# A change to a kernel

A Trainium2 kernel in raw Bass. Each change is traced through the code before it is run; then its result is given, and at the end why.

## The inputs

The reference program's inputs, by name, type and shape:

~~~text
x: float32 [8192, 128]
adj: float32 [8192, 8192]
L0_gnn_weight: float32 [128, 128]
L1_gnn_W_msg: float32 [128, 128]
L1_gnn_b_msg: float32 [128]
L1_gnn_W_ih: float32 [384, 128]
L1_gnn_W_hh: float32 [384, 128]
L1_gnn_b_ih: float32 [384]
L1_gnn_b_hh: float32 [384]
~~~

## The kernel

This version passes the check below. Parts that the changes do not touch are left out, as marked.

~~~python
import concourse.bass as bass
from concourse import mybir
from contextlib import ExitStack
def gnn_resnorm_kernel(nc, adj_blocks, x_t, x, w0, wmsg_t, b_msg, wih_t, whh_t, b_ih, b_hh, out):
    f32, f32r = mybir.dt.float32, mybir.dt.float32r
    ALU, ACT = mybir.AluOpType, mybir.ActivationFunctionType
    D = 128
    N = x.shape[0]
    W = 512
    NT = N // W
    KC = W // 128
    LN_EPS, DEG_EPS = 1e-5, 1e-6
    NP, NU, WP = N // 1024, 32, 1024
    BAND = (0, 2)
    LATE = 3
    SELF_PANELS = 2
    def kept_unit(P, j):
        return j // 4 == P or (P in BAND and j // 4 == P + 1)
    def early_unit(P, j):
        return j // 4 < P or kept_unit(P, j)
    def early(i, k):
        return early_unit(i // 2, 2 * k)
    def stage_products(P):
        return [(R, j) for R in range(P, NP) for j in range(4 * P - 4, 4 * P)] if P else []
    def stage_units(P):
        mult = stage_products(P)
        kept = [(P, j) for j in range(NU) if kept_unit(P, j)]
        far = [(P, j) for j in range(4 * P, NU) if not kept_unit(P, j)]
        head, tail = mult[:max(0, len(mult) - LATE)], mult[max(0, len(mult) - LATE):]
        mixed = sorted([((q + 0.5) / len(head), 0, t) for q, t in enumerate(head)] +
                       [((q + 0.5) / len(far), 1, t) for q, t in enumerate(far)])
        body = [t for _, _, t in mixed]
        cut = min(len(body), 14 if P else 24)
        return body[:cut] + kept + body[cut:] + tail
# ... lines 35 to 53 left out
    LANDS, REUSE = 0.93, 0.6
    SUM, SUM_LOW, SUM_FIRST, FOLD = 0.92, 1.0, 0.8, 0.5
    PRODUCT, SELF, DEGREES, SUPPORT, FEATURE, EVICT = 1.38, 0.72, 0.68, 0.72, 1.9, 1.1
# ... lines 57 to 72 left out
    while at_pe < len(pe_work) or at_sum < NT1:
# ... lines 74 to 127 left out
        elif kind == "sum":
            P = stage_of[of]
# ... lines 130 to 155 left out
    NN = len(T2)
# ... lines 157 to 162 left out
    last_row, G, HW = rows3[-1], NT - 1, W // 2
# ... lines 164 to 167 left out
    def normed_row(n, d):
        return next((i for i in rows2 if end2[i] + d == n), None)
    def gru_row(n, d):
        return next((i for i in rows3[:-1] if gru_at[i] + d == n), None)
    def half(h):
        return slice(h * HW, (h + 1) * HW)
    RING2, RING3 = [0, 1, 2, 3], [0, 1, 2, 3, 15, 16]
# ... lines 175 to 188 left out
    NHI = 3
# ... lines 190 to 192 left out
    with ctx:
        def sb(name, shape, dt=f32, at=ctx):
            return at.enter_context(nc.sbuf_tensor(name, shape, dt))
        def sem(name):
            return ctx.enter_context(nc.semaphore(name))
# ... lines 198 to 206 left out
        tall = sb("tall", [128, W])
# ... lines 208 to 216 left out
            msgt = sb("msgt", [128, W], at=s)
        msgl = sb("msgl", [128, W], f32r)
# ... lines 219 to 230 left out
        msgh = sb("msgh", [128, W], f32r)
# ... lines 232 to 236 left out
        def row_sums(R):
            return feat0[:, R * WP // 128:(R + 1) * WP // 128, :].rearrange("p c d -> p (c d)")
# ... lines 239 to 247 left out
        ident = sb("ident", [128, 128])
        w0_s = sb("w0_s", [128, D])
        wmsg_s = sb("wmsg_s", [128, D])
# ... lines 251 to 255 left out
        bmsg_s = sb("bmsg_s", [128, 1])
        bih_s = sb("bih_s", [128, 3])
        bhh_s = sb("bhh_s", [128, 3])
        brz = sb("brz", [128, 2])
        weights = [(wmsg_s[:, :], wmsg_t), (wih_s[:, :], wih_t), (whh_s[:, :], whh_t)]
        biases = [(bih_s[:, :], b_ih), (bhh_s[:, :], b_hh), (bmsg_s[:, :], b_msg)]
        NW = len(weights)
        quad = ctx.enter_context(nc.psum_tensor("quad", [128, KC, W], f32))
        bank = [quad[:, c, :] for c in range(KC)]
        bank += [ctx.enter_context(nc.psum_tensor(f"bank{i}", [128, W], f32)) for i in range(KC, 8)]
# ... lines 266 to 269 left out
        g_hidden, g_input = slice(D, 4 * D), slice(0, 3 * D)
        last_msg_bank = (bank[5], bank[4])
        def slot(s):
            if s < 4:
                return ring[:, s]
            if s < 12:
                return kept[:, s - 4]
            if s < 15:
                return pool3[:, s - 12]
            return more[:, s - 15]
        def raw(s):
            return slot(s).rearrange("p (c r) -> p c r", c=KC)
        def unit(s):
            return slot(s).rearrange("p (u r) -> p u r", u=2)
        def group_bank(g, h):
            return bank[(g + len(groups)) % 2 * 2 + h]
        def low(n):
            s = slot_of2[n]
            return lo[:, s] if s < 4 else more_lo[:, s - 15]
        slot_in = [sem(f"slot_in{s}") for s in range(17)]
        xt_in = sem("xt_in")
        xin_in = [sem(f"xin_in{s}") for s in range(2)]
        stored = [sem(f"stored{s}") for s in range(2)]
        w0_in, biases_in, weights_in = sem("w0_in"), sem("biases_in"), sem("weights_in")
        consts, zeroed = sem("consts"), sem("zeroed")
        fold_done, brz_ready = sem("fold_done"), sem("brz_ready")
        sum_done, csum_ready, deg_done, deg_ready, dinv_ready = (
            sem("sum_done"), sem("csum_ready"), sem("deg_done"), sem("deg_ready"), sem("dinv_ready"))
        supp_done, feat0_ready, prod_done, evicted, seeded, half_done, last_out = (
            sem("supp_done"), sem("feat0_ready"), sem("prod_done"), sem("evicted"), sem("seeded"),
            sem("half_done"), sem("last_out"))
        half_tile = sem("half_tile")
        hi_ready, lo_ready, tile_done = sem("hi_ready"), sem("lo_ready"), sem("tile_done")
        first_done, tall_ready, turned = sem("first_done"), sem("tall_ready"), sem("turned")
        own_ready = sem("own_ready")
        y_ready, stats_ready, var_ready, veps_ready, rstd_ready = (
            sem("y_ready"), sem("stats_ready"), sem("var_ready"), sem("veps_ready"), sem("rstd_ready"))
        x1_ready, x1_hi_ready, x1_whole, spilled = (
            sem("x1_ready"), sem("x1_hi_ready"), sem("x1_whole"), sem("spilled"))
        agg_ready, xsum_ready, x1t_done, x1t_ready, x1t_split = (
            sem("agg_ready"), sem("xsum_ready"), sem("x1t_done"), sem("x1t_ready"), sem("x1t_split"))
        w_hi_ready, w_split, diag_ready, bias_done, bias_ready = (
            sem("w_hi_ready"), sem("w_split"), sem("diag_ready"), sem("bias_done"), sem("bias_ready"))
        wmsg_hi, wmsg_split, agg_hi, agg_split = sem("wmsg_hi"), sem("wmsg_split"), sem("agg_hi"), sem("agg_split")
        gates_seeded, h_done = sem("gates_seeded"), sem("h_done")
        msg_done, msg_ready, msg_split, gates_done, rz_ready = (
            sem("msg_done"), sem("msg_ready"), sem("msg_split"), sem("gates_done"), sem("rz_ready"))
        nmul_done, npre_ready, n_ready = sem("nmul_done"), sem("npre_ready"), sem("n_ready")
        diff_done, new_ready = sem("diff_done"), sem("new_ready")
        out_ready = sem("out_ready")
        halves_done, half_sum, u_done, last_stored = (
            sem("halves_done"), sem("half_sum"), sem("u_done"), sem("last_stored"))
        def group_left(eng, g):
            eng.wait_ge(evicted, g + 1)
        block = ctx.enter_context(nc.Block())
        @block.sync
        def _(sp):
            def load(s, i, k):
                P, Q, rows = i // 2, k // 2, (i % 2) * W
                for h in range(2):
                    src = adj_blocks[P * 8 + (P - Q) % 8, 2 * (k % 2) + h, :, :, rows:rows + W]
                    sp.dma_start(raw(s)[:, 2 * h:2 * h + 2, :], src).then_inc(slot_in[s], 16)
            def load_xt(P):
                if P:
                    sp.wait_ge(supp_done, P)
                sp.dma_start(xt[:, :], x_t[:, P * WP:(P + 1) * WP]).then_inc(xt_in, 16)
            def slot_free1(m):
                sp.wait_ge(sum_done, m + 1)
                if early_unit(*T1[m]):
                    sp.wait_ge(prod_done, product_no[T1[m]])
            for n, (P, j) in enumerate(T1):
                if before1[n] is not None:
                    slot_free1(before1[n])
                s = slot_of1[n]
                sp.dma_start(unit(s), adj_blocks[P * NP + (P - j // 4) % NP, j % 4]).then_inc(slot_in[s], 16)
                if n in xt_after:
                    load_xt(xt_after[n])
            for n, (i, k) in enumerate(T2):
                s = slot_of2[n]
                if before2[n] is not None:
# ... lines 350 to 355 left out
            for h in range(2):
                c = last_row * KC + 2 * h
                sp.wait_ge(out_ready, G + 1 + h)
                sp.dma_start(out_rows[:, c:c + 2, :], y[:, G % 2, 2 * h:2 * h + 2, :]).then_inc(last_stored, 16)
            sp.wait_ge(last_stored, 32)
        @block.tensor
        def _(pe):
            def support(P):
                pe.wait_ge(xt_in, P * 16 + 16)
                if P:
                    pe.wait_ge(feat0_ready, P)
                for c in range(WP // 128):
                    mm = pe.matmul(p_supp[c // KC][:, (c % KC) * D:(c % KC + 1) * D], xt[:, c * 128:(c + 1) * 128],
                                   w0_s[:, :], start=True, stop=True)
                mm.then_inc(supp_done, 1)
            def degrees(P):
                pe.wait_ge(csum_ready, P + 1)
                if P:
                    pe.wait_ge(deg_ready, P)
                for b in range(WP // 128):
                    mm = pe.matmul(p_deg[:, b:b + 1], csum[:, b * 128:(b + 1) * 128], ones[:, :], start=True, stop=True)
                mm.then_inc(deg_done, 1)
# ... lines 378 to 395 left out
            def add_self(P, g, begins):
                for c in range(WP // 128):
                    pe.matmul(group_bank(g, c // KC)[:, c % KC * 128:(c % KC + 1) * 128],
                              feat0[:, P * WP // 128 + c, :], ident[:, :],
                              start=begins and g < NP and c % KC == 0, stop=False, skip_group_check=True)
            pe.wait_ge(consts, 2)
            pe.wait_ge(zeroed, 3)
            pe.wait_ge(w0_in, 16)
            support(0)
            pe.wait_ge(diag_ready, 2)
            pe.matmul(bank[6][:, :], y[:, 1, 0, :], y[:, 0, :, :].rearrange("p q d -> p (q d)"), start=True, stop=True)\
              .then_inc(bias_done, 1)
            def half_product(P, j, h):
                n, g = at1[(P, j)], group_of[(P, j)]
                if h == 1:
                    pe.wait_ge(slot_in[slot_of1[n]], loads1[n] * 16)
                for u in range(2):
                    mm = pe.matmul(group_bank(g, h)[:, :], feat0[:, j * 2 + u, :],
                                   unit(slot_of1[n])[:, u, h * W:(h + 1) * W], start=False,
                                   stop=j == 4 * P + 3 and u == 1, skip_group_check=True)
                if h == 0:
                    mm.then_inc(prod_done, 1)
                elif j == 4 * P + 3:
                    mm.then_inc(half_done, 1)
# ... lines 420 to 435 left out
            def layer(n, stationary, acc, start, stop):
                for c in range(KC):
                    fh, fl = stationary(c)
                    ah, al = hi[:, n % NHI, c, :], low(n)[:, c, :]
                    pe.matmul(acc[:, :], fh, ah, start=start and c == 0, stop=False, skip_group_check=True)
                    pe.matmul(acc[:, :], fh, al, start=False, stop=False, skip_group_check=True)
                    mm = pe.matmul(acc[:, :], fl, ah, start=False, stop=stop and c == KC - 1, skip_group_check=True)
                    if c == 1 and n >= N2:
                        mm.then_inc(half_tile, 1)
                return mm
            def layer0(n):
                i, k = T2[n]
                j = rows2.index(i)
                pe.wait_ge(lo_ready, n + 1)
                if n == start2[i] and j < 2:
                    group_left(pe, len(groups) - 2)
                if n == start2[i] and j >= 2:
                    pe.wait_ge(tall_ready, j - 1)
                layer(n, lambda c: (f0[:, n % 2, c, 0, :], f0[:, n % 2, c, 1, :]), acc0[j % 2],
                      n == start2[i], n == end2[i]).then_inc(first_done, 1)
            def layer1(n):
# ... lines 457 to 468 left out
                if begin and j >= len(rows2) + 2:
                    pe.wait_ge(agg_ready, j - len(rows2) - 1)
                pe.wait_ge(x1_whole, norm_no[k] + 1)
                layer(n, lambda c: (x1s[:, k * KC + c, 0, :], x1s[:, k * KC + c, 1, :]), acc1[j % 2],
                      begin, stop).then_inc(tile_done, 1)
            def turn(i):
                q = norm_no[i]
                if i in whole:
                    pe.wait_ge(last_out, q + 1)
                else:
                    pe.wait_ge(tall_ready, rows2.index(i) + 1)
                if q >= 2:
                    pe.wait_ge(y_ready, q - 1)
                for c in range(KC):
                    of = part[:, i * W + c * 128:i * W + (c + 1) * 128] if i in whole else tall[:, c * 128:(c + 1) * 128]
                    mm = pe.transpose(tr[q % 2][:, c * D:(c + 1) * D], of, ident[:, :])
                mm.then_inc(turned, 1)
            def x1t_step(i):
                g = gru_no[i]
                pe.wait_ge(xsum_ready, g + 1)
                if g:
                    pe.wait_ge(x1t_split, g)
                for c in range(KC):
                    mm = pe.transpose(p_x[:, c * 128:(c + 1) * 128], xin[:, g % 2, c, :], ident[:, :])
                mm.then_inc(x1t_done, 1)
            def message(out, of):
                pe.matmul(out, wmsgh_s[:, :], msgh[:, of], start=True, stop=False, skip_group_check=True)
                pe.matmul(out, wmsgh_s[:, :], msgl[:, of], start=False, stop=False, skip_group_check=True)
                pe.matmul(out, wmsgl_s[:, :], msgh[:, of], start=False, stop=True, skip_group_check=True).then_inc(msg_done, 1)
            def msg_step(i):
                g = gru_no[i]
                pe.wait_ge(agg_split, g + 1)
                if g:
                    pe.wait_ge(msg_ready, 2 * g)
                message(p_msg[:, :], slice(0, W))
            def gates(c, cols, xh, xl, wh, wl, stop):
                of = slice(c * 128, (c + 1) * 128)
                pe.matmul(quad[:, c, cols], xh[:, of], wh[:, :], start=False, stop=False, skip_group_check=True)
                pe.matmul(quad[:, c, cols], xl[:, of], wh[:, :], start=False, stop=False, skip_group_check=True)
                return pe.matmul(quad[:, c, cols], xh[:, of], wl[:, :], start=False, stop=stop, skip_group_check=True)
            def h_step(i):
                g = gru_no[i]
                pe.wait_ge(x1t_split, g + 1)
                if g == 0:
                    pe.wait_ge(w_split, 1)
                for c in range(KC):
                    pe.wait_ge(gates_seeded, KC * g + c + 1)
                    mm = gates(c, g_hidden, x1th, x1tl, whhh_s, whhl_s, False)
                mm.then_inc(h_done, 1)
            def gates_step(i):
                g = gru_no[i]
                pe.wait_ge(msg_split, g + 1)
                for c in range(KC):
                    mm = gates(c, g_input, msgh, msgl, wihh_s, wihl_s, True)
                mm.then_inc(gates_done, 1)
            def last_tile(n, h):
                acc, k = acc1[(len(rows2) + G + h) % 2], T2[n][1]
                pe.wait_ge(lo_ready, n + 1)
                if h == 1:
                    pe.wait_ge(agg_ready, G)
                for c in range(KC):
                    ah, al = hi[:, n % NHI, c, half(h)], low(n)[:, c, half(h)]
                    fh, fl = x1s[:, k * KC + c, 0, :], x1s[:, k * KC + c, 1, :]
                    pe.matmul(acc[:, half(h)], fh, ah, start=h == 1 and n == NN - 2 and c == 0, stop=False,
                              skip_group_check=True)
                    pe.matmul(acc[:, half(h)], fh, al, start=False, stop=False, skip_group_check=True)
                    mm = pe.matmul(acc[:, half(h)], fl, ah, start=False, stop=n == NN - 1 and c == KC - 1,
                                   skip_group_check=True)
                if n == NN - 1:
                    mm.then_inc(halves_done, 1)
            def last_h(h):
                pe.wait_ge(x1t_split, G + 1)
                for c in (2 * h, 2 * h + 1):
                    pe.wait_ge(gates_seeded, KC * G + c + 1)
                    gates(c, g_hidden, x1th, x1tl, whhh_s, whhl_s, False)
            def last_msg(h):
                pe.wait_ge(agg_split, G + 1 + h)
                if h == 0:
                    pe.wait_ge(msg_ready, 2 * G)
                else:
                    pe.wait_ge(x1t_split, G + 1)
                message(last_msg_bank[h][:, half(0)], half(h))
            def last_gates(h):
                pe.wait_ge(msg_split, G + 1 + h)
                for c in (2 * h, 2 * h + 1):
                    mm = gates(c, g_input, msgh, msgl, wihh_s, wihl_s, True)
                mm.then_inc(gates_done, 1)
            turn(whole[1])
            for R, j in burst[last][2:]:
                half_product(R, j, 0)
            layer0(0)
            turn(whole[0])
            layer0(1)
            layer1(0)
            for n in range(1, NN - 2):
                if 2 <= n < N2:
                    layer0(n)
                i = normed_row(n, 1)
                if i is not None:
                    turn(i)
                if n < NN - 2:
                    layer1(n)
                i = gru_row(n, 1)
                if i is not None:
                    x1t_step(i)
                i = gru_row(n, 4)
                if i is not None:
                    msg_step(i)
                i = gru_row(n, 5)
                if i is not None:
                    h_step(i)
                i = gru_row(n, 6)
                if i is not None:
                    gates_step(i)
                if n == NN - 4:
                    x1t_step(last_row)
            last_tile(NN - 2, 0)
            last_tile(NN - 1, 0)
            last_h(0)
            last_msg(0)
            last_h(1)
            last_tile(NN - 2, 1)
            last_gates(0)
            last_tile(NN - 1, 1)
            last_msg(1)
            last_gates(1)
        @block.scalar
        def _(act):
            act.dma_start(w0_s[:, :], w0).then_inc(w0_in, 16)
            for dst, src in biases:
                act.dma_start(dst, src).then_inc(biases_in, 16)
            act.wait_ge(bias_done, 1)
            act.activation(bias4[:, :, :].rearrange("p q d -> p (q d)"), bank[6][:, :], ACT.Copy).then_inc(bias_ready, 1)
            def feature(P):
                t0 = P * WP // 128
                act.wait_ge(deg_done, P + 1)
                act.activation(dege[:, :], p_deg[:, 0:WP // 128], ACT.Copy, bias=DEG_EPS).then_inc(deg_ready, 1)
                act.wait_ge(supp_done, P + 1)
                act.wait_ge(dinv_ready, P + 1)
                for c in range(WP // 128):
                    ins = act.activation(feat0[:, t0 + c, :], p_supp[c // KC][:, (c % KC) * D:(c % KC + 1) * D], ACT.Copy,
                                         scale=dinv[:, t0 + c:t0 + c + 1])
                ins.then_inc(feat0_ready, 1)
            def leave(t):
                g = group_of[t]
                if groups[g][1][-1] != t or g == len(groups) - 1:
                    return
                R = groups[g][0]
                act.wait_ge(prod_done, product_no[t])
                for h in range(2):
                    i = 2 * R + h
                    ins = act.activation(part[:, i * W:(i + 1) * W], group_bank(g, h)[:, :], ACT.Copy)
                ins.then_inc(evicted, 1)
                if NP <= g + 2 < len(groups):
                    seed(g + 2)
            def seed(g):
                R = groups[g][0]
                act.wait_ge(evicted, g - 1)
                for h in range(2):
                    i = 2 * R + h
                    ins = act.activation(group_bank(g, h)[:, :], part[:, i * W:(i + 1) * W], ACT.Copy)
                ins.then_inc(seeded, 1)
            def hi_tile(n):
# ... lines 632 to 638 left out
                else:
                    act.wait_ge(half_tile, n - NHI - N2 + 1)
                    act.activation(hi[:, n % NHI, 0:2], raw(slot_of2[n])[:, 0:2], ACT.Copy)
                    act.wait_ge(tile_done, n - NHI + 1)
                    act.activation(hi[:, n % NHI, 2:4], raw(slot_of2[n])[:, 2:4], ACT.Copy).then_inc(hi_ready, 1)
                    return
                ins = act.activation(hi[:, n % NHI], raw(slot_of2[n]), ACT.Copy)
                if n >= N2:
                    ins.then_inc(hi_ready, 1)
            def hi_f0(n):
                i, k = T2[n]
                if n < N2:
                    if n == 0:
                        act.wait_ge(feat0_ready, NP)
                    if n >= 2:
                        act.wait_ge(first_done, n - 1)
                    act.activation(f0[:, n % 2, :, 0, :], feat0[:, k * KC:(k + 1) * KC, :], ACT.Copy)\
                        .then_inc(hi_ready, 1)
            def x1_hi(i):
                q = norm_no[i]
                act.wait_ge(x1_ready, q + 1)
                act.activation(x1s[:, i * KC:(i + 1) * KC, 0, :], y[:, q % 2], ACT.Copy).then_inc(x1_hi_ready, 1)
            def spill(i):
                j = rows2.index(i)
                act.wait_ge(tile_done, end2[i] + 1)
                act.wait_ge(tall_ready, j + 1)
                act.activation(part[:, i * W:(i + 1) * W], acc1[j % 2][:, :], ACT.Copy).then_inc(spilled, 1)
            def split_weights():
                act.wait_ge(weights_in, NW * 16)
                act.activation(wihh_s[:, 0:D], wih_s[:, 2 * D:3 * D], ACT.Copy)
                act.activation(wihh_s[:, D:2 * D], wih_s[:, 0:D], ACT.Copy)
                act.activation(wihh_s[:, 2 * D:3 * D], wih_s[:, D:2 * D], ACT.Copy, scale=-1.0)
                act.activation(whhh_s[:, 0:D], whh_s[:, 0:D], ACT.Copy)
                act.activation(whhh_s[:, D:2 * D], whh_s[:, D:2 * D], ACT.Copy, scale=-1.0)
                act.activation(whhh_s[:, 2 * D:3 * D], whh_s[:, 2 * D:3 * D], ACT.Copy).then_inc(w_hi_ready, 1)
            def x1t_step(i):
                g = gru_no[i]
                act.wait_ge(x1t_done, g + 1)
                if g:
                    act.wait_ge(h_done, g)
                act.activation(x1th[:, :], p_x[:, :], ACT.Copy).then_inc(x1t_ready, 1)
            def seed_gates(i, c):
                g = gru_no[i]
                if g == 0:
                    act.wait_ge(y_ready, NT)
                    act.wait_ge(bias_ready, 1)
                else:
                    act.wait_ge(npre_ready, g)
                act.activation(quad[:, c, :], bias4[:, :, :].rearrange("p q d -> p (q d)"), ACT.Copy).then_inc(gates_seeded, 1)
            def split_message_weights():
                act.wait_ge(y_ready, NT)
                act.activation(wmsgh_s[:, :], wmsg_s[:, :], ACT.Copy).then_inc(wmsg_hi, 1)
            def agg_step(i):
                g = gru_no[i]
                act.wait_ge(agg_ready, g + 1)
                if g:
                    act.wait_ge(gates_done, g)
                act.activation(msgh[:, :], tall[:, :], ACT.Copy).then_inc(agg_hi, 1)
            def last_agg(h):
                act.wait_ge(agg_ready, G + 1 + h)
                act.wait_ge(gates_done, G)
                act.activation(msgh[:, half(h)], tall[:, half(h)], ACT.Copy).then_inc(agg_hi, 1)
            def msg_step(i):
                g = gru_no[i]
                act.wait_ge(msg_done, g + 1)
                act.activation(msgt[:, :], p_msg[:, :], ACT.Relu, bias=bmsg_s[:, 0:1]).then_inc(msg_ready, 1)
                act.activation(msgh[:, :], p_msg[:, :], ACT.Relu, bias=bmsg_s[:, 0:1]).then_inc(msg_ready, 1)
            def rz_step(i):
                act.wait_ge(gates_done, gru_no[i] + 1)
                act.activation(rz[:, :, :, :].rearrange("p c q d -> p c (q d)"), g_rz, ACT.Sigmoid).then_inc(rz_ready, 1)
            def n_step(i):
                act.wait_ge(npre_ready, gru_no[i] + 1)
                act.activation(gn[:, :, :], gn[:, :, :], ACT.Tanh).then_inc(n_ready, 1)
            def last_relu(h):
                act.wait_ge(msg_done, G + 1 + h)
                act.activation(msgt[:, half(h)], last_msg_bank[h][:, half(0)], ACT.Relu, bias=bmsg_s[:, 0:1])\
                   .then_inc(msg_ready, 1)
                act.activation(msgh[:, half(h)], last_msg_bank[h][:, half(0)], ACT.Relu, bias=bmsg_s[:, 0:1])\
                   .then_inc(msg_ready, 1)
            def last_rz(h):
                own = slice(2 * h, 2 * h + 2)
                act.wait_ge(gates_done, G + 1 + h)
                act.activation(rz[:, own, :, :].rearrange("p c q d -> p c (q d)"), g_rz[:, own, :], ACT.Sigmoid)\
                   .then_inc(rz_ready, 1)
            def last_n(h):
                own = slice(2 * h, 2 * h + 2)
                act.wait_ge(npre_ready, G + 1 + h)
                act.activation(gn[:, own, :], gn[:, own, :], ACT.Tanh).then_inc(n_ready, 1)
            for P in range(NP):
                for t in before_degrees[P]:
                    leave(t)
                feature(P)
# ... lines 731 to 740 left out
            x1_hi(whole[0])
            for n in range(3, NN):
                hi_tile(n)
                hi_f0(n)
# ... lines 745 to 761 left out
                i = gru_row(n, 5)
                if i is not None:
                    x1t_step(i)
                i = gru_row(n, 7)
                if i is not None:
                    msg_step(i)
                i = gru_row(n, 9)
                if i is not None:
                    rz_step(i)
                i = gru_row(n, 11)
                if i is not None:
                    n_step(i)
                if n >= NN - 4:
                    seed_gates(last_row, n - NN + 4)
            x1t_step(last_row)
            last_agg(0)
            last_relu(0)
            last_rz(0)
            last_n(0)
            last_agg(1)
            last_relu(1)
            last_rz(1)
            last_n(1)
        @block.vector
        def _(dve):
            dve.memset(ones[:, :], 1.0).then_inc(zeroed, 1)
            dve.memset(mhalf[:, :], -0.5).then_inc(zeroed, 1)
            dve.memset(eps_ln[:, :, :], LN_EPS).then_inc(zeroed, 1)
            dve.wait_ge(biases_in, 48)
            dve.wait_ge(consts, 2)
            dve.tensor_tensor(brz[:, 0:1], bih_s[:, 0:1], bhh_s[:, 0:1], ALU.add)
            dve.scalar_tensor_tensor(brz[:, 1:2], bih_s[:, 1:2], -1.0, bhh_s[:, 1:2], ALU.mult, ALU.subtract)\
               .then_inc(brz_ready, 1)
            dve.memset(y[:, 1, 0, :], 1.0).then_inc(diag_ready, 1)
            dve.wait_ge(brz_ready, 1)
            for q, b in enumerate((bih_s[:, 2:3], brz[:, 0:1], brz[:, 1:2], bhh_s[:, 2:3])):
                ins = dve.tensor_scalar(y[:, 0, q, :], ident[:, :], b, 1.0, ALU.mult, ALU.mult)
            ins.then_inc(diag_ready, 1)
            def flat(tile):
                return tile.rearrange("p c r -> p (c r)")
            cs = flat(colsum[:, :, :])
            folds = 0
            for P in range(NP):
                own = [t for t in stage_units(P) if t[0] == P]
                for R, j in stage_units(P):
                    n = at1[(R, j)]
                    of = unit(slot_of1[n])
                    if n:
                        dve.wait_ge(sum_done, n)
                    dve.wait_ge(slot_in[slot_of1[n]], loads1[n] * 16)
                    if (R, j) == own[0]:
                        if P:
                            dve.wait_ge(csum_ready, P)
                        if P < 2:
                            dve.tensor_copy(cs, slot(slot_of1[n])).then_inc(sum_done, 1)
                        else:
                            dve.tensor_tensor(colsum[:, 0, :], row_sums(P), of[:, 0, :], ALU.add)
                            dve.tensor_copy(colsum[:, 1, :], of[:, 1, :]).then_inc(sum_done, 1)
                    elif R == P:
                        dve.tensor_tensor(cs, cs, slot(slot_of1[n]), ALU.add).then_inc(sum_done, 1)
                    elif j == 0:
                        dve.tensor_tensor(row_sums(R), of[:, 0, :], of[:, 1, :], ALU.add).then_inc(sum_done, 1)
                    else:
                        dve.tensor_tensor(row_sums(R), row_sums(R), of[:, 0, :], ALU.add).then_inc(fold_done, 1)
                        folds += 1
                        dve.wait_ge(fold_done, folds)
                        dve.tensor_tensor(row_sums(R), row_sums(R), of[:, 1, :], ALU.add).then_inc(sum_done, 1)
                    if n == row_ends[P]:
                        dve.wait_ge(sum_done, n + 1)
                        if P:
                            dve.wait_ge(deg_done, P)
                        else:
                            dve.wait_ge(bias_done, 1)
                        dve.tensor_tensor(csum, colsum[:, 0, :], colsum[:, 1, :], ALU.add).then_inc(csum_ready, 1)
            def split_lo(n):
                i, k = T2[n]
                dve.wait_ge(hi_ready, n + 1)
                ins = dve.tensor_tensor(flat(low(n)), flat(raw(slot_of2[n])), flat(hi[:, n % NHI]).bitcast(f32),
                                        ALU.subtract)
                if n < N2:
                    ins = dve.tensor_tensor(f0[:, n % 2, :, 1, :], feat0[:, k * KC:(k + 1) * KC, :],
                                            f0[:, n % 2, :, 0, :].bitcast(f32), ALU.subtract)
                ins.then_inc(lo_ready, 1)
            def norm_stats(at, src):
                for c in range(KC):
                    ins = dve.bn_stats(stats[:, at % 2, c, :], src(c))
                ins.then_inc(stats_ready, 1)
                dve.wait_ge(stats_ready, at + 1)
                for c in range(KC):
                    ins = dve.bn_aggr(mv[:, at % 2, c, :], stats[:, at % 2, c, :])
                ins.then_inc(var_ready, 1)
            def normalize(at, src, dst):
                dve.wait_ge(rstd_ready, at + 1)
                for c in range(KC):
                    ins = dve.tensor_scalar(dst(c), src(c), mv[:, at % 2, c, 0:1], rstd[:, at % 2, c, :],
                                            ALU.subtract, ALU.mult)
                return ins
            def tall_step(i):
                j = rows2.index(i)
                dve.wait_ge(first_done, end2[i] + 1)
                if norm_no[i] > len(whole):
                    dve.wait_ge(turned, norm_no[i])
                dve.tensor_tensor(tall[:, :], part[:, i * W:(i + 1) * W], acc0[j % 2][:, :], ALU.add)\
                   .then_inc(tall_ready, 1)
            def own_step(i):
                q = norm_no[i]
                dve.wait_ge(xin_in[q % 2], (q // 2) * 16 + 16)
                for c in range(KC):
                    ins = dve.scalar_tensor_tensor(xin[:, q % 2, c, :], feat0[:, i * KC + c, :],
                                                   dinv[:, i * KC + c:i * KC + c + 1], xin[:, q % 2, c, :],
                                                   ALU.mult, ALU.add)
                ins.then_inc(own_ready, 1)
            def row_step(i):
# ... lines 875 to 880 left out
                for c in range(KC):
                    ins = dve.scalar_tensor_tensor(y[:, q % 2, c, :], tr[q % 2][:, c * D:(c + 1) * D],
                                                   dinv[:, i * KC + c:i * KC + c + 1], xin[:, q % 2, c, :],
                                                   ALU.mult, ALU.add)
                ins.then_inc(y_ready, 1)
                dve.wait_ge(y_ready, q + 1)
                norm_stats(q, lambda c: y[:, q % 2, c, :])
            def x1_step(i):
                q = norm_no[i]
                normalize(q, lambda c: y[:, q % 2, c, :], lambda c: y[:, q % 2, c, :]).then_inc(x1_ready, 1)
            def x1_lo(i):
                q = norm_no[i]
                dve.wait_ge(x1_hi_ready, q + 1)
                dve.tensor_tensor(x1s[:, i * KC:(i + 1) * KC, 1, :], y[:, q % 2],
                                  x1s[:, i * KC:(i + 1) * KC, 0, :].bitcast(f32), ALU.subtract).then_inc(x1_whole, 1)
            def agg_step(i):
                g = gru_no[i]
                acc = acc1[(len(rows2) + g) % 2]
                dve.wait_ge(tile_done, end3[i] + 1)
                if g:
                    dve.wait_ge(msg_done, g)
                if i in whole:
                    ins = dve.tensor_copy(tall[:, :], acc[:, :])
                else:
                    dve.wait_ge(spilled, rows2.index(i) + 1)
                    ins = dve.tensor_tensor(tall[:, :], part[:, i * W:(i + 1) * W], acc[:, :], ALU.add)
                ins.then_inc(agg_ready, 1)
            def split_weights():
                dve.wait_ge(w_hi_ready, 1)
                dve.tensor_tensor(wihl_s[:, 0:D], wih_s[:, 2 * D:3 * D], wihh_s[:, 0:D].bitcast(f32), ALU.subtract)
                dve.tensor_tensor(wihl_s[:, D:2 * D], wih_s[:, 0:D], wihh_s[:, D:2 * D].bitcast(f32), ALU.subtract)
                dve.scalar_tensor_tensor(wihl_s[:, 2 * D:3 * D], wih_s[:, D:2 * D], -1.0, wihh_s[:, 2 * D:3 * D].bitcast(f32),
                                         ALU.mult, ALU.subtract)
                dve.tensor_tensor(whhl_s[:, 0:D], whh_s[:, 0:D], whhh_s[:, 0:D].bitcast(f32), ALU.subtract)
                dve.scalar_tensor_tensor(whhl_s[:, D:2 * D], whh_s[:, D:2 * D], -1.0, whhh_s[:, D:2 * D].bitcast(f32),
                                         ALU.mult, ALU.subtract)
                dve.tensor_tensor(whhl_s[:, 2 * D:3 * D], whh_s[:, 2 * D:3 * D], whhh_s[:, 2 * D:3 * D].bitcast(f32),
                                  ALU.subtract).then_inc(w_split, 1)
            def split_message_weights():
                dve.wait_ge(wmsg_hi, 1)
                dve.tensor_tensor(wmsgl_s[:, :], wmsg_s[:, :], wmsgh_s[:, :].bitcast(f32), ALU.subtract).then_inc(wmsg_split, 1)
            def agg_lo(i):
                g = gru_no[i]
                dve.wait_ge(agg_hi, g + 1)
                if g == 0:
                    dve.wait_ge(wmsg_split, 1)
                dve.tensor_tensor(msgl[:, :], tall[:, :], msgh[:, :].bitcast(f32), ALU.subtract).then_inc(agg_split, 1)
            def last_agg_lo(h):
                dve.wait_ge(agg_hi, G + 1 + h)
                dve.tensor_tensor(msgl[:, half(h)], tall[:, half(h)], msgh[:, half(h)].bitcast(f32), ALU.subtract)\
                   .then_inc(agg_split, 1)
            def x1t_lo(i):
                g = gru_no[i]
                dve.wait_ge(x1t_ready, g + 1)
                dve.tensor_tensor(x1tl[:, :], p_x[:, :], x1th[:, :].bitcast(f32), ALU.subtract).then_inc(x1t_split, 1)
            def msg_lo(i):
                g = gru_no[i]
                dve.wait_ge(msg_ready, 2 * g + 2)
                dve.tensor_tensor(msgl[:, :], msgt[:, :], msgh[:, :].bitcast(f32), ALU.subtract).then_inc(msg_split, 1)
            def npre_step(i):
                g = gru_no[i]
                dve.wait_ge(rz_ready, g + 1)
                if g:
                    dve.wait_ge(new_ready, g)
                dve.tensor_tensor(gn[:, :, :], g_hn, rz[:, :, 0, :], ALU.mult).then_inc(nmul_done, 1)
                dve.wait_ge(nmul_done, g + 1)
                dve.tensor_tensor(gn[:, :, :], gn[:, :, :], g_in, ALU.add).then_inc(npre_ready, 1)
            def u_step(i):
                g = gru_no[i]
                dve.wait_ge(rz_ready, g + 1)
                if g:
                    dve.wait_ge(out_ready, g)
                dve.scalar_tensor_tensor(newt[:, :, :], rz[:, :, 1, :], -2.0, xin[:, g % 2], ALU.add, ALU.mult)\
                   .then_inc(u_done, 1)
            def new_step(i):
                g = gru_no[i]
                dve.wait_ge(n_ready, g + 1)
                dve.tensor_tensor(gn[:, :, :], gn[:, :, :], rz[:, :, 1, :], ALU.mult).then_inc(diff_done, 1)
                dve.wait_ge(u_done, g + 1)
                dve.wait_ge(diff_done, g + 1)
                dve.tensor_tensor(newt[:, :, :], gn[:, :, :], newt[:, :, :], ALU.subtract).then_inc(new_ready, 1)
            def out_stats(i):
                g = gru_no[i]
                dve.wait_ge(new_ready, g + 1)
                norm_stats(NT + g, lambda c: newt[:, c, :])
            def out_step(i):
                g = gru_no[i]
                if g >= 2:
                    dve.wait_ge(stored[g % 2], (g // 2) * 16)
                normalize(NT + g, lambda c: newt[:, c, :], lambda c: y[:, g % 2, c, :]).then_inc(out_ready, 1)
            def half_out(h):
                g = len(groups) - 1
                if h == 1:
                    dve.wait_ge(half_done, 1)
                else:
                    dve.wait_ge(prod_done, len(products))
                rows = part[:, (2 * groups[g][0] + h) * W:(2 * groups[g][0] + h + 1) * W]
                dve.tensor_copy(rows, group_bank(g, h)[:, :]).then_inc(last_out, 1)
            def last_sum():
                i, acc = last_row, acc1[(len(rows2) + G) % 2]
                dve.wait_ge(halves_done, 1)
                dve.wait_ge(msg_done, G)
                dve.wait_ge(spilled, rows2.index(i) + 1)
                dve.tensor_tensor(tall[:, half(0)], part[:, i * W:i * W + HW], acc[:, half(0)], ALU.add).then_inc(agg_ready, 1)
                dve.tensor_tensor(tall[:, half(1)], part[:, i * W + HW:(i + 1) * W], acc[:, half(1)], ALU.add)\
                   .then_inc(half_sum, 1)
            def last_sum2():
                dve.wait_ge(halves_done, 2)
                dve.wait_ge(half_sum, 1)
                dve.tensor_tensor(tall[:, half(1)], tall[:, half(1)], acc1[(len(rows2) + G + 1) % 2][:, half(1)], ALU.add)\
                   .then_inc(agg_ready, 1)
            def last_lo(h):
                dve.wait_ge(msg_ready, 2 * G + 2 + 2 * h)
                dve.tensor_tensor(msgl[:, half(h)], msgt[:, half(h)], msgh[:, half(h)].bitcast(f32), ALU.subtract)\
                   .then_inc(msg_split, 1)
            def last_npre(h):
                own = slice(2 * h, 2 * h + 2)
                dve.wait_ge(rz_ready, G + 1 + h)
                dve.wait_ge(new_ready, G)
                dve.tensor_tensor(gn[:, own, :], g_hn[:, own, :], rz[:, own, 0, :], ALU.mult).then_inc(nmul_done, 1)
                dve.wait_ge(nmul_done, G + 1 + h)
                dve.tensor_tensor(gn[:, own, :], gn[:, own, :], g_in[:, own, :], ALU.add).then_inc(npre_ready, 1)
                dve.wait_ge(out_ready, G)
                dve.scalar_tensor_tensor(newt[:, own, :], rz[:, own, 1, :], -2.0, xin[:, G % 2, own, :], ALU.add, ALU.mult)\
                   .then_inc(u_done, 1)
            def last_newt(h):
                own = slice(2 * h, 2 * h + 2)
                dve.wait_ge(n_ready, G + 1 + h)
                dve.tensor_tensor(gn[:, own, :], gn[:, own, :], rz[:, own, 1, :], ALU.mult).then_inc(diff_done, 1)
                dve.wait_ge(u_done, G + 1 + h)
                dve.wait_ge(diff_done, G + 1 + h)
                dve.tensor_tensor(newt[:, own, :], gn[:, own, :], newt[:, own, :], ALU.subtract).then_inc(new_ready, 1)
            def last_norm(h):
                at = NT + G
                dve.wait_ge(new_ready, G + 1 + h)
                for c in (2 * h, 2 * h + 1):
                    ins = dve.bn_stats(stats[:, at % 2, c, :], newt[:, c, :])
                ins.then_inc(stats_ready, 1)
                dve.wait_ge(stats_ready, at + 1 + h)
                for c in (2 * h, 2 * h + 1):
                    ins = dve.bn_aggr(mv[:, at % 2, c, :], stats[:, at % 2, c, :])
                ins.then_inc(var_ready, 1)
                dve.wait_ge(rstd_ready, at + 1 + h)
                dve.wait_ge(stored[G % 2], (G // 2) * 16)
                for c in (2 * h, 2 * h + 1):
                    ins = dve.tensor_scalar(y[:, G % 2, c, :], newt[:, c, :], mv[:, at % 2, c, 0:1], rstd[:, at % 2, c, :],
                                            ALU.subtract, ALU.mult)
                ins.then_inc(out_ready, 1)
            split_lo(0)
# ... lines 1030 to 1040 left out
            x1_lo(whole[0])
            for n in range(2, NN):
                split_lo(n)
                i = normed_row(n, 2)
# ... lines 1045 to 1076 left out
                i = gru_row(n, 10)
                if i is not None:
                    u_step(i)
                i = gru_row(n, 11)
                if i is not None:
                    new_step(i)
                if n == NN - 1:
                    x1t_lo(last_row)
                i = gru_row(n, 12)
                if i is not None:
                    out_stats(i)
                i = gru_row(n, 15)
                if i is not None:
                    out_step(i)
            last_sum()
            last_agg_lo(0)
            out_step(rows3[-2])
            last_lo(0)
            last_npre(0)
            last_sum2()
            last_newt(0)
            last_agg_lo(1)
            last_lo(1)
            last_norm(0)
            last_npre(1)
            last_newt(1)
            last_norm(1)
        @block.gpsimd
        def _(pool):
            pool.memset(ident[:, :], 0.0).then_inc(consts, 1)
            pool.wait_ge(consts, 1)
            pool.affine_select(out=ident[:, :], in_=ident[:, :], compare_op=ALU.not_equal, fill=1.0,
                               base=0, pattern=[[-1, 128]], channel_multiplier=1).then_inc(consts, 1)
            pool.wait_ge(zeroed, 3)
            for P in range(NP):
                t0 = P * WP // 128
                pool.wait_ge(deg_ready, P + 1)
                pool.tensor_tensor(dinv[:, t0:t0 + WP // 128], dege[:, :], mhalf[:, :], ALU.pow).then_inc(dinv_ready, 1)
            def load_rows(q):
                i = norm_rows[q]
                if q < 2:
                    pool.wait_ge(prod_done, product_no[(NP - 1, 5)])
                else:
                    pool.wait_ge(y_ready, q - 1)
                pool.dma_start(xin[:, q % 2], x_rows[:, i * KC:(i + 1) * KC, :]).then_inc(xin_in[q % 2], 16)
            def deviation(at):
                pool.wait_ge(var_ready, at + 1)
                pool.tensor_tensor(var[:, at % 2], mv[:, at % 2, :, 1:2], eps_ln[:, :, :], ALU.add).then_inc(veps_ready, 1)
                pool.wait_ge(veps_ready, at + 1)
                pool.tensor_tensor(rstd[:, at % 2], var[:, at % 2], mhalf[:, 0:KC].rearrange("p (c o) -> p c o", o=1), ALU.pow)\
                    .then_inc(rstd_ready, 1)
# ... lines 1128 to 1133 left out
            def xsum(g):
                i = rows3[g]
                if g < 2:
                    pool.wait_ge(x1_whole, NT)
                else:
                    pool.wait_ge(x1t_done, g - 1)
                    pool.wait_ge(new_ready, g - 1)
                pool.tensor_tensor(xin[:, g % 2], x1s[:, i * KC:(i + 1) * KC, 0, :].bitcast(f32),
                                   x1s[:, i * KC:(i + 1) * KC, 1, :].bitcast(f32), ALU.add).then_inc(xsum_ready, 1)
            xsum(0)
            xsum(1)
            for g, i in enumerate(rows3[:-1]):
                if 1 <= g < NT - 1:
                    xsum(g + 1)
# ... lines 1148 to 1150 left out
            for h in range(2):
                at, own = NT + G, slice(2 * h, 2 * h + 2)
                pool.wait_ge(var_ready, at + 1 + h)
                pool.tensor_tensor(var[:, at % 2, own], mv[:, at % 2, own, 1:2], eps_ln[:, own, :], ALU.add).then_inc(veps_ready, 1)
                pool.wait_ge(veps_ready, at + 1 + h)
                pool.tensor_tensor(rstd[:, at % 2, own], var[:, at % 2, own],
# ... lines 1157 to 1159 left out
def kernel(x, adj, L0_gnn_weight, L1_gnn_W_msg, L1_gnn_b_msg, L1_gnn_W_ih, L1_gnn_W_hh, L1_gnn_b_ih, L1_gnn_b_hh):
# ... lines 1161 to 1163 left out
    W, NP, D = 1024, 8, 128
# ... lines 1165 to 1183 left out
    aps = {n: nc.dram_tensor(n, v.shape, mybir.dt.from_np(v.dtype), kind="ExternalInput").ap()
           for n, v in arrays.items()}
    out = nc.dram_tensor("out", (NP * W, D), mybir.dt.float32, kind="ExternalOutput").ap()
# ... lines 1187 to 1189 left out
~~~

## The check

Each version is built for the chip and then run in the instruction-level simulator with its race detector on. The run must end, and the outputs must be finite and agree with the reference within bounds. A version can fail by a data race, a semaphore race, a deadlock, NaN or inf, wrong values, a read of memory that it has not written, or a refusal by the build. The simulator fills memory that was never written with NaN and refuses most reads of bytes that still belong to an earlier tile.

## Change 1, to the kernel above

~~~diff
--- before.py
+++ after.py
@@ -317,8 +317,9 @@
         nmul_done, npre_ready, n_ready = sem("nmul_done"), sem("npre_ready"), sem("n_ready")
         diff_done, new_ready = sem("diff_done"), sem("new_ready")
         out_ready = sem("out_ready")
-        halves_done, half_sum, u_done, last_stored = (
-            sem("halves_done"), sem("half_sum"), sem("u_done"), sem("last_stored"))
+        halves_done, half_sum, u_done, last_whole, last_stored = (
+            sem("halves_done"), sem("half_sum"), sem("u_done"), sem("last_whole"),
+            sem("last_stored"))
         def group_left(eng, g):
             eng.wait_ge(evicted, g + 1)
         block = ctx.enter_context(nc.Block())
@@ -542,12 +543,13 @@
                     pe.wait_ge(gates_seeded, KC * G + c + 1)
                     gates(c, g_hidden, x1th, x1tl, whhh_s, whhl_s, False)
             def last_msg(h):
-                pe.wait_ge(agg_split, G + 1 + h)
+                pe.wait_ge(agg_ready, G + 1 + h)
                 if h == 0:
                     pe.wait_ge(msg_ready, 2 * G)
                 else:
                     pe.wait_ge(x1t_split, G + 1)
-                message(last_msg_bank[h][:, half(0)], half(h))
+                pe.matmul(last_msg_bank[h][:, half(0)], wmsg_s[:, :], tall[:, half(h)], start=True, stop=True)\
+                  .then_inc(msg_done, 1)
             def last_gates(h):
                 pe.wait_ge(msg_split, G + 1 + h)
                 for c in (2 * h, 2 * h + 1):
@@ -586,10 +588,10 @@
             last_tile(NN - 1, 0)
             last_h(0)
             last_msg(0)
+            last_tile(NN - 2, 1)
+            last_tile(NN - 1, 1)
+            last_gates(0)
             last_h(1)
-            last_tile(NN - 2, 1)
-            last_gates(0)
-            last_tile(NN - 1, 1)
             last_msg(1)
             last_gates(1)
         @block.scalar
@@ -694,10 +696,6 @@
                 if g:
                     act.wait_ge(gates_done, g)
                 act.activation(msgh[:, :], tall[:, :], ACT.Copy).then_inc(agg_hi, 1)
-            def last_agg(h):
-                act.wait_ge(agg_ready, G + 1 + h)
-                act.wait_ge(gates_done, G)
-                act.activation(msgh[:, half(h)], tall[:, half(h)], ACT.Copy).then_inc(agg_hi, 1)
             def msg_step(i):
                 g = gru_no[i]
                 act.wait_ge(msg_done, g + 1)
@@ -711,8 +709,7 @@
                 act.activation(gn[:, :, :], gn[:, :, :], ACT.Tanh).then_inc(n_ready, 1)
             def last_relu(h):
                 act.wait_ge(msg_done, G + 1 + h)
-                act.activation(msgt[:, half(h)], last_msg_bank[h][:, half(0)], ACT.Relu, bias=bmsg_s[:, 0:1])\
-                   .then_inc(msg_ready, 1)
+                act.wait_ge(gates_done, G)
                 act.activation(msgh[:, half(h)], last_msg_bank[h][:, half(0)], ACT.Relu, bias=bmsg_s[:, 0:1])\
                    .then_inc(msg_ready, 1)
             def last_rz(h):
@@ -774,11 +771,9 @@
                 if n >= NN - 4:
                     seed_gates(last_row, n - NN + 4)
             x1t_step(last_row)
-            last_agg(0)
             last_relu(0)
             last_rz(0)
             last_n(0)
-            last_agg(1)
             last_relu(1)
             last_rz(1)
             last_n(1)
@@ -787,18 +782,19 @@
             dve.memset(ones[:, :], 1.0).then_inc(zeroed, 1)
             dve.memset(mhalf[:, :], -0.5).then_inc(zeroed, 1)
             dve.memset(eps_ln[:, :, :], LN_EPS).then_inc(zeroed, 1)
-            dve.wait_ge(biases_in, 48)
-            dve.wait_ge(consts, 2)
-            dve.tensor_tensor(brz[:, 0:1], bih_s[:, 0:1], bhh_s[:, 0:1], ALU.add)
-            dve.scalar_tensor_tensor(brz[:, 1:2], bih_s[:, 1:2], -1.0, bhh_s[:, 1:2], ALU.mult, ALU.subtract)\
-               .then_inc(brz_ready, 1)
-            dve.memset(y[:, 1, 0, :], 1.0).then_inc(diag_ready, 1)
-            dve.wait_ge(brz_ready, 1)
-            for q, b in enumerate((bih_s[:, 2:3], brz[:, 0:1], brz[:, 1:2], bhh_s[:, 2:3])):
-                ins = dve.tensor_scalar(y[:, 0, q, :], ident[:, :], b, 1.0, ALU.mult, ALU.mult)
-            ins.then_inc(diag_ready, 1)
             def flat(tile):
                 return tile.rearrange("p c r -> p (c r)")
+            def lay_biases():
+                dve.wait_ge(biases_in, 48)
+                dve.wait_ge(consts, 2)
+                dve.tensor_tensor(brz[:, 0:1], bih_s[:, 0:1], bhh_s[:, 0:1], ALU.add)
+                dve.scalar_tensor_tensor(brz[:, 1:2], bih_s[:, 1:2], -1.0, bhh_s[:, 1:2], ALU.mult, ALU.subtract)\
+                   .then_inc(brz_ready, 1)
+                dve.memset(y[:, 1, 0, :], 1.0).then_inc(diag_ready, 1)
+                dve.wait_ge(brz_ready, 1)
+                for q, b in enumerate((bih_s[:, 2:3], brz[:, 0:1], brz[:, 1:2], bhh_s[:, 2:3])):
+                    ins = dve.tensor_scalar(y[:, 0, q, :], ident[:, :], b, 1.0, ALU.mult, ALU.mult)
+                ins.then_inc(diag_ready, 1)
             cs = flat(colsum[:, :, :])
             folds = 0
             for P in range(NP):
@@ -806,6 +802,8 @@
                 for R, j in stage_units(P):
                     n = at1[(R, j)]
                     of = unit(slot_of1[n])
+                    if n == 8:
+                        lay_biases()
                     if n:
                         dve.wait_ge(sum_done, n)
                     dve.wait_ge(slot_in[slot_of1[n]], loads1[n] * 16)
@@ -925,10 +923,6 @@
                 if g == 0:
                     dve.wait_ge(wmsg_split, 1)
                 dve.tensor_tensor(msgl[:, :], tall[:, :], msgh[:, :].bitcast(f32), ALU.subtract).then_inc(agg_split, 1)
-            def last_agg_lo(h):
-                dve.wait_ge(agg_hi, G + 1 + h)
-                dve.tensor_tensor(msgl[:, half(h)], tall[:, half(h)], msgh[:, half(h)].bitcast(f32), ALU.subtract)\
-                   .then_inc(agg_split, 1)
             def x1t_lo(i):
                 g = gru_no[i]
                 dve.wait_ge(x1t_ready, g + 1)
@@ -990,7 +984,11 @@
                 dve.tensor_tensor(tall[:, half(1)], tall[:, half(1)], acc1[(len(rows2) + G + 1) % 2][:, half(1)], ALU.add)\
                    .then_inc(agg_ready, 1)
             def last_lo(h):
-                dve.wait_ge(msg_ready, 2 * G + 2 + 2 * h)
+                dve.wait_ge(msg_done, G + 1 + h)
+                dve.tensor_scalar(msgt[:, half(h)], last_msg_bank[h][:, half(0)], bmsg_s[:, 0:1], 0.0, ALU.add, ALU.max)\
+                   .then_inc(last_whole, 1)
+                dve.wait_ge(last_whole, h + 1)
+                dve.wait_ge(msg_ready, 2 * G + 1 + h)
                 dve.tensor_tensor(msgl[:, half(h)], msgt[:, half(h)], msgh[:, half(h)].bitcast(f32), ALU.subtract)\
                    .then_inc(msg_split, 1)
             def last_npre(h):
@@ -1089,13 +1087,11 @@
                 if i is not None:
                     out_step(i)
             last_sum()
-            last_agg_lo(0)
             out_step(rows3[-2])
             last_lo(0)
             last_npre(0)
             last_sum2()
             last_newt(0)
-            last_agg_lo(1)
             last_lo(1)
             last_norm(0)
             last_npre(1)
~~~

### Trace

1. The hunks, in order.
 - A new semaphore `last_whole`.
 - `last_msg(h)` waits on `agg_ready` in place of `agg_split`, and runs one fp32 matmul of `wmsg_s` and `tall` into `last_msg_bank[h]` (bank 5, then bank 4).
 - The PE tail is reordered: both h=1 tiles come before `last_gates(0)`, and `last_h(1)` comes after it.
 - ACT `last_agg` and its calls are removed.
 - ACT `last_relu` drops the `msgt` write, gains `gates_done, G`, and increments `msg_ready` once.
 - The DVE bias layout moves into `lay_biases()`, called at n == 8.
 - DVE `last_agg_lo` and its calls are removed.
 - DVE `last_lo` computes `msgt` from PSUM, increments `last_whole`, and waits `msg_ready, 2 * G + 1 + h`.

2. `agg_ready` values. The regular steps bring it to G. `last_sum` raises it to G+1 after `tall[:, half(0)]`, and `last_sum2` raises it to G+2 after `tall[:, half(1)]`. Thus `pe.wait_ge(agg_ready, G + 1 + h)` names the finished half each time. With HW = 256, `last_msg(0)` reads columns 0-255 while the remaining DVE writes touch 256-511, so the operands are disjoint. Both DVE updates come from one engine in order, so the count cannot be met by the wrong one.

3. Are `tall` and `wmsg_s` legal and written? `tall` is f32 by the default of `sb` and PE already transposes it. `wmsg_s` is f32 [128, D], so both sides are plain fp32, as in `support`. `weights_in` is waited by ACT for all three loads in `split_weights`; the hidden ACT lines place that call. PE reaches this point after `agg_split` for g = 0, which follows `wmsg_split` and `wmsg_hi`, whose ACT instruction itself reads `wmsg_s`. The output is 256 fp32 columns, or 1024 bytes, inside one bank. No later printed line overwrites either operand.

4. Which old users still hold banks 5 and 4? For h=0 the wait `msg_ready, 2 * G` remains, covering both relus of the previous row. For h=1 the wait `x1t_split, G + 1` remains, covering the DVE read of `p_x`. The assignments of `p_msg`, `p_x` and `acc1` are on left-out lines. The waits fit `p_msg` in bank 5 and `p_x` in bank 4, but this is not taken as proof.

5. `msgh` after the removal of `last_agg`. That block carried `gates_done, G`, protecting `msgh` from the previous row's `gates_step`. The new `last_relu` has the same wait before its write. The previous `msg_lo` read precedes `msg_split` G, on which `gates_step` waits, so it is covered too. `msgl` is written after `msg_ready` 2G+1, which ACT raises after that same `gates_done`.

6. Counts in `last_lo`. The regular rows add 2 each to `msg_ready`, giving 2G. `last_relu(0)` makes 2G+1 and `last_relu(1)` makes 2G+2, equal to `2 * G + 1 + h`. `last_whole` is 1, then 2, matching `h + 1`, and it orders the same-engine read of `msgt` that the Trainium skill's Vector page says program order alone does not protect. `msg_done` is G+1, then G+2. `bmsg_s` is covered by `biases_in, 48`, waited once on DVE in `lay_biases`.

7. Can the new tail deadlock? PE: tiles h=0, `last_h(0)`, `last_msg(0)` on `agg_ready` G+1 from `last_sum`, which needs `halves_done` 1 from the tile already issued. Tiles h=1 need `lo_ready` and `agg_ready` G. `last_gates(0)` needs `msg_split` G+1 from `last_lo(0)`, which needs `msg_done` G+1 and `last_relu(0)`. `last_sum2` needs `halves_done` 2, issued before `last_gates(0)`. `last_newt(0)` needs `last_n(0)`, which follows `last_rz(0)` and `last_npre(0)`. Then `last_msg(1)` gets `agg_ready` G+2, and `last_relu(1)` and `last_lo(1)` follow. The chain advances throughout.

8. Does the swap of `last_h(1)` and `last_gates(0)` break accumulation? Half 0 uses quad banks 0 and 1, half 1 uses banks 2 and 3. Each bank still receives hidden products before input products, all with `start=False` on a seeded bank. `last_rz(0)` and `last_npre(0)` read banks 0 and 1 while PE fills 2 and 3, so these overlap on different banks.

9. Does `lay_biases()` at n = 8 stall the start? In stage 0 `mult` is empty, `kept` has 8 units and `far` has 24, so `cut = 24` puts all far units first. Units 0 to 8 are far and not early, so `slot_free1` asks only `sum_done` for them. PE waits at `diag_ready, 2`, but the DVE sums before n = 8 need no PE work. Biases come from unconditional ACT DMAs, and `consts` from Pool without a DVE wait. The `bias_done` wait is at `row_ends[0]`; the stage's own sums run through n = 31, after the layout has been issued. This closes, with `y` storage declared on left-out lines and both its writes still before `diag_ready` 2.

10. Who reads `last_msg_bank[0]` after `msg_done` reaches G+1? ACT: `act.activation(msgh[:, half(h)], last_msg_bank[h][:, half(0)], ACT.Relu, ...)`, after `msg_done` and `gates_done, G`. DVE: `dve.tensor_scalar(msgt[:, half(h)], last_msg_bank[h][:, half(0)], ...)`, after `msg_done` only. Both read bank 5, all 128 partitions, columns 0-255. The `msg_ready` wait on DVE stands after its PSUM read, so does it order the pair? It orders only the later subtraction. ACT waits on nothing that `last_lo` raises before its own read. The pair is unordered in both directions.

11. Is a read against a read harmless? The Trainium skill's PSUM page states that ScalarE and VectorE may not access one bank and quadrant at the same time, reads against reads included; the hardware raises `PSUM_COLLISION` and readers mostly get wrong data. Before the change both relus ran on ACT, and DVE read only SBUF after `msg_ready`, so the bank had one reader. The same pair recurs for h=1 on bank 4 after `msg_done` G+2: ACT stands at `last_relu(1)` and DVE at `last_lo(1)`, both released by the same increment.

12. Weighing. Operands, counts, WAR waits and progress close in steps 2 to 9. The two-engine reads of banks 5 and 4 are left open by every printed wait, and h=0 is met first. The values read would agree if the checker treated reads as harmless, which keeps a pass possible. By the stated bank rule, a data race in the form of a PSUM bank conflict is the forecast.

Verdict before the run: it fails with a data race (chance of passing: 42 in 100).

### Result

The version failed with a data race.

~~~text
PsumBankConflict: PSUM bank conflict (core 0): Activation READ(bank5) and the earlier DVE READ(bank5) both use PSUM bank 5, partitions 0-31, and nothing orders them: the earlier instruction is DVE instruction #1380 and engine Activation is only synchronized with DVE instructions through #1374.
Prior Instruction I-12779 : DVE TensorScalarPtr wait:S[msg_done]>=16 out=[dt.float32@msgt_set:[[512, 128], [1, 256]]] in=[dt.float32@bank5_set:[[512, 128], [1, 256]], dt.float32@bmsg_s_set:[[1, 128], [1, 1]], 0] op0=AluOpType.add reverse0=False op1=AluOpType.max reverse1=False apply_transpose=False is_tensor_scalar_addr=False is_scalar_tensor_tensor=False is_tensor_tensor_scan=False negate_second_output=False  update:S[last_whole]++1
Current Instruction I-10106 : ACT Activation wait:S[gates_done]>=15 out=[dt.float32r@msgh_set:[[512, 128], [1, 256]]] in=[dt.float32@bank5_set:[[512, 128], [1, 256]], dt.float32@bmsg_s_set:[[1, 128], [1, 1]], 1, 0] func=ActivationFunctionType.Relu  update:S[msg_ready]++1
~~~

## Trying a fix

Step 10 found this fault: Activation is `last_relu(0)` with gates_done>=15, G; DVE #1380 is the `tensor_scalar` of `last_lo(0)` with msg_done>=16, G + 1. Both read bank5. The `msg_ready` wait must precede that read; h=1 on bank 4 gets the same cure from these lines.

~~~diff
--- before.py
+++ after.py
@@ -986,8 +986,8 @@
             def last_lo(h):
                 dve.wait_ge(msg_done, G + 1 + h)
+                dve.wait_ge(msg_ready, 2 * G + 1 + h)
                 dve.tensor_scalar(msgt[:, half(h)], last_msg_bank[h][:, half(0)], bmsg_s[:, 0:1], 0.0, ALU.add, ALU.max)\
                    .then_inc(last_whole, 1)
                 dve.wait_ge(last_whole, h + 1)
-                dve.wait_ge(msg_ready, 2 * G + 1 + h)
                 dve.tensor_tensor(msgl[:, half(h)], msgt[:, half(h)], msgh[:, half(h)].bitcast(f32), ALU.subtract)\
                    .then_inc(msg_split, 1)
~~~

ACT raises `msg_ready` to 2G+1 and 2G+2 on completing its reads of banks 5 and 4, so DVE reads each bank afterwards. The same wait still orders `msgh` before the subtraction. `last_relu` needs only `msg_done` and `gates_done`, nothing from `last_lo`, so no cycle arises, and no count changes. The remaining risk is a later fault in the reordered tail, where the homes of `acc1` and `p_x` are left out; the printed waits make that unlikely. Chance of passing: 89 in 100.

The patched version passed the check.

The run confirms that the earlier `msg_ready` wait removes the conflict on bank 5 and that nothing later fails; the patched version was not run on a chip. It cures the fault and gives up only the overlap of the two bank reads. The forecast's "nothing from `last_lo`" is false for h=1: `msg_done` G+2 follows `last_gates(0)`, which waits for `msg_split` G+1 from `last_lo(0)`. No cycle follows.

## Why change 1 failed

The deciding rule comes from the message and the Trainium skill's PSUM page: two engines may not use one bank and quadrant at the same time, reads included. Before the change ACT alone read the message products in PSUM, in queue order, and DVE took `msgt` and `msgh` from SBUF. By that page a run of the failing version on the chip would be spoiled when the reads overlap. That is not run.

The trace in hindsight. Steps 10 and 11 decided it. Step 12's doubt, whether the checker treats two reads as harmless, is settled by the message. The pass of the patched version, which keeps the single fp32 message matmul, the reordered PE tail and `lay_biases()`, agrees with steps 2 to 9 on those parts in the simulator. Step 4 left the homes of `p_msg`, `p_x` and `acc1` open because those lines are left out, and step 3 leaned on the unprinted place where `split_weights` is called. The h=1 pair of step 11 follows from the printed lines, but no run tested it alone: the message names only bank 5, and the patch orders both halves.

To carry over. When a change lets two engines access one PSUM bank in the same 32-partition quadrant, check that something orders those accesses, even if both only read. A wait that does so must stand before the later access, not after it.
